# A change to a kernel

A Trainium2 kernel in raw Bass. Each change is traced through the code before it is run; then its result is given, and at the end why.

## The inputs

From the reference program:

~~~python
kernel_name = 'mk_adaln_ffn_d2_seqx_r4_f7fab0'
~~~

The reference program's inputs, by name, type and shape:

~~~text
x: float32 [8, 256, 256]
itok_B_0_2: int32 [8]
itok_B_0_8: int32 [8]
L0_cond_Wi0: float32 [5, 256, 1024]
L0_cond_Wi1: float32 [5, 256, 1024]
L0_cond_Wo: float32 [5, 1024, 256]
L0_cond_sWi0: float32 [256, 1024]
L0_cond_sWi1: float32 [256, 1024]
L0_cond_sWo: float32 [1024, 256]
L0_cond_g0: float32 [512, 256]
L0_cond_g1: float32 [256, 2]
L0_ffn_ln_gamma: float32 [256]
L0_ffn_ln_beta: float32 [256]
L0_ffn_router_w: float32 [8, 256]
L0_ffn_gate_up_w: float32 [8, 1024, 256]
L0_ffn_down_w: float32 [8, 256, 512]
L1_cond_W1: float32 [10, 256, 64]
L1_cond_b1: float32 [10, 64]
L1_cond_W2: float32 [10, 64, 256]
L1_cond_b2: float32 [10, 256]
L1_cond_gamma: float32 [10, 256]
L1_cond_beta: float32 [10, 256]
L1_ffn_w1: float32 [1024, 256]
L1_ffn_b1: float32 [1024]
L1_ffn_w2: float32 [256, 1024]
L1_ffn_b2: float32 [256]
~~~

## The kernel

This version passes the check below. Parts that the changes do not touch are left out, as marked.

~~~python
from contextlib import ExitStack
import numpy as np
import concourse.bass as bass
from concourse import mybir
P = 128
F32, F16, BF16, I32 = mybir.dt.float32, mybir.dt.float16, mybir.dt.bfloat16, mybir.dt.int32
ALU = mybir.AluOpType
ACT = mybir.ActivationFunctionType
AX = mybir.AxisListType.X
SX, SW = 16.0, 1024.0
SH = 256.0
SN, SE, SHE = 8.0, 256.0, 64.0
MAGIC = 1.5 * 2.0 ** 23
# ... lines 14 to 20 left out
def linker(eng, sem, base=0):
# ... lines 22 to 31 left out
def build(nc, x, xT, itokA, itokC, Wi0, Wi1, Wo, sWi0, sWi1, sWo, g0, g1T, gamma0, beta0, routerT, guT, dnT,
          cW1, cb1T, cW2, cb2, cgammaT, cbetaT, w1T, b1T, w2T, b2, out, stop=None):
    NB, S, D = x.shape
    TOK = NB * S
    NT = TOK // P
    TB = S // P
    KD = D // P
    NEA, _, F = Wi0.shape
# ... lines 40 to 45 left out
    NL, _, A = cW1.shape
# ... lines 47 to 49 left out
    assert (D, F, S, FE, NBLK % UNR) == (256, 1024, 256, 512, 0)
# ... lines 51 to 53 left out
    with ExitStack() as ctx:
# ... lines 55 to 60 left out
        xb_sb = sb("xb_sb", [P, TB, D])
# ... lines 62 to 65 left out
        gelu_g = sb("gelu_g", [P, 2, S])
        hid = sb("hid", [P, 2, S])
        hid_hl = sb("hid_hl", [P, 2, 2, 2, S], F16)
        S_out = sb("S_out", [P, TB, D])
        E_out = sb("E_out", [P, TB, D])
        XN = sb("XN", [P, TB, D])
        xnT = sb("xnT", [P, KD, S])
# ... lines 73 to 77 left out
        ident = sb("ident", [P, P])
        upper = sb("upper", [P, P])
        ones = sb("ones", [P, P])
        iota_row = sb("iota_row", [P, P])
        iota_p = sb("iota_p", [P, 1])
# ... lines 83 to 87 left out
        tiny = sb("tiny", [P, 64])
        gT = tiny[:, 0:4]
        logit2, mx1, dl2, ex2 = tiny[0:1, 4:6], tiny[0:1, 6:7], tiny[0:1, 8:10], tiny[0:1, 10:12]
        sm1, rs1, w2row, ebase = tiny[0:1, 12:13], tiny[0:1, 13:14], tiny[0:1, 14:16], tiny[0:1, 16:18]
        wbc, rstd, vpe = tiny[:, 18:20], tiny[:, 20:22], tiny[:, 22:24]
        mhalf, eps2 = tiny[:, 24:26], tiny[:, 42:44]
        mv = tiny[:, 26:30].rearrange("p (t s) -> p t s", t=2)
        bst = tiny[:, 30:42].rearrange("p (t s) -> p t s", t=2)
# ... lines 96 to 112 left out
        pD = halves[1][:, 0:2, :]
# ... lines 114 to 129 left out
        consts, dve_link, pool_link = sem("consts"), sem("dve_link"), sem("pool_link")
# ... lines 131 to 172 left out
        with nc.Block() as blk:
            @blk.sync
            def _(sp):
# ... lines 176 to 227 left out
                def store_xn(g):
                    sp.wait_ge(res_done, g + 1)
                    sp.dma_start(res_dram.rearrange("(b t p) d -> p b t d", t=TB, p=P)[:, bass.ds(g, 1)],
                                 xb_sb[:, :, :]).then_inc(res_stored, 16)
                    sp.wait_ge(xn_ready, g + 1)
                    sp.dma_start(xn_dram.rearrange("(b t p) d -> p b t d", t=TB, p=P)[:, bass.ds(g, 1)],
# ... lines 234 to 250 left out
            def _(pool):
                link = linker(pool, consts)
                link(nc.gpsimd.memset(ident[:, :], 0.0))
                link(nc.gpsimd.memset(ones[:, :], 1.0))
                link(nc.gpsimd.memset(tiny[:, 16:26], -0.5))
                link(nc.gpsimd.memset(ebase, float(np.e)))
                link(nc.gpsimd.memset(eps2, 1e-5))
                link(nc.gpsimd.affine_select(out=ident[:, :], in_=ident[:, :], compare_op=ALU.not_equal, fill=1.0,
                                             base=0, pattern=[[-1, P]], channel_multiplier=1))
                link(nc.gpsimd.affine_select(out=upper[:, :], in_=ones[:, :], compare_op=ALU.is_gt, fill=0.0,
# ... lines 261 to 263 left out
                link(nc.gpsimd.iota(iota_p[:, :], pattern=[[1, 1]], base=0, channel_multiplier=1,
# ... lines 265 to 269 left out
                def gate(g):
                    lk = linker(pool, pool_link, g * POOL_LINKS)
                    pool.wait_ge(dlt_done, g + 1)
                    nc.gpsimd.tensor_tensor(ex2, ebase, dl2, ALU.pow).then_inc(ex_done, 1)
                    pool.wait_ge(y_done, g + 1)
                    pool.wait_ge(xb_in, g * 16 + 16)
                    xb = xb_sb[:, :, :]
                    nc.gpsimd.tensor_tensor(xb, xb, XN[:, :, :], ALU.add).then_inc(res_done, 1)
                    pool.wait_ge(bn_done, g + 1)
                    lk(nc.gpsimd.tensor_tensor(vpe, mv[:, :, 1], eps2, ALU.add))
                    nc.gpsimd.tensor_tensor(rstd, vpe, mhalf, ALU.pow).then_inc(rstd_done, 1)
                    pool.wait_ge(nrm_done, g + 1)
                    gb = gam[:, :].unsqueeze(1).to_broadcast([P, TB, D])
                    bb = bet[:, :].unsqueeze(1).to_broadcast([P, TB, D])
                    lk(nc.gpsimd.tensor_tensor(XN[:, :, :], XN[:, :, :], gb, ALU.mult))
                    nc.gpsimd.tensor_tensor(XN[:, :, :], XN[:, :, :], bb, ALU.add).then_inc(xn_ready, 1)
                    assert lk.n[0] == POOL_LINKS
                gate(0)
                with pool.Fori(1, NB) as g:
                    gate(g)
            @blk.scalar
            def _(act):
                def early(n):
                    src, hi, lo, scale, arrived = early_piece(n)
                    act.wait_ge(arrived, 32 if arrived in x_in else 16)
                    nc.scalar.activation(hi, src, ACT.Copy, scale=scale).then_inc(early_hi, 1)
                def iteration(i):
                    first = isinstance(i, int) and i == 0
                    for p in range(NP):
                        n = i * NP + p
                        q = p % 2
                        act.wait_ge(up_done, n + 1)
                        if not (first and p == 0):
                            act.wait_ge(h_done, n)
                        nc.scalar.activation(gelu_g[:, :, :], pG[q][:, :].rearrange("p (c s) -> p c s", c=2),
                                             ACT.Gelu_apprx_tanh, scale=1.0 / (SX * SW)).then_inc(gelu_done, 1)
                        for m in EARLY_OF[p] if first else []:
                            early(m)
                        for u in PIECES[p]:
                            src, hi, lo, scale, b, loads = conv_piece(u, i)
                            act.wait_ge(buf_in[b], loads * 16)
                            if u == 0 and not first:
                                act.wait_ge(up_done, i * NP)
                            if u == 4 and not first:
                                act.wait_ge(dn_done, i * NP)
                            if u == 6 and first:
                                act.wait_ge(early_lo, len(EARLY))
                            nc.scalar.activation(hi, src, ACT.Copy, scale=scale).then_inc(conv_hi, 1)
                        act.wait_ge(h_done, n + 1)
# ... lines 319 to 324 stand in the diff
                with act.Fori(1, NB) as i:
                    iteration(i)
            @blk.vector
            def _(dve):
                held = dve.alloc_register("held_dve")
                def early(n):
                    src, hi, lo, scale, arrived = early_piece(n)
                    dve.wait_ge(early_hi, n + 1)
                    nc.vector.scalar_tensor_tensor(lo, src, scale, hi, ALU.mult, ALU.subtract).then_inc(early_lo, 1)
                for n in range(PRO):
                    early(n)
                dve.wait_ge(gate_in, 48)
                dve.wait_ge(consts, 10)
                def evac(dst, count):
                    dve.wait_ge(dn_done, count)
                    nc.vector.tensor_scalar(dst[:, :, :], pD[:, :, 0:D], 1.0 / (SH * SW), None,
                                            ALU.mult).then_inc(ev_done, 1)
                def gate(slot, g, lk):
                    if slot == 1:
                        dve.wait_ge(gt_done, g + 1)
                        nc.vector.tensor_copy(gT, pR[:, 0:4]).then_inc(gTc_done, 1)
                    if slot == 2:
                        dve.wait_ge(hg_done, g + 1)
                        for j in range(2):
                            lk(nc.vector.scalar_tensor_tensor(junk_row, pR[0:1, 0:D], 0.0, g1_row[:, j, :],
                                                              ALU.max, ALU.mult, accum_out=logit2[:, j:j + 1]))
                        lk(nc.vector.tensor_reduce(mx1, logit2, AX, ALU.max))
                        nc.vector.tensor_scalar(dl2, logit2, mx1, None, ALU.subtract).then_inc(dlt_done, 1)
                    if slot == 3:
                        dve.wait_ge(ex_done, g + 1)
                        lk(nc.vector.tensor_reduce(sm1, ex2, AX, ALU.add))
                        lk(nc.vector.reciprocal(rs1, sm1))
                        nc.vector.tensor_scalar(w2row, ex2, rs1, None, ALU.mult).then_inc(w_done, 1)
                    if slot == 4:
                        dve.wait_ge(wb_done, g + 1)
                        lk(nc.vector.tensor_copy(wbc, pR[:, 0:2]))
                        lk(nc.vector.tensor_scalar(S_out[:, :, :], S_out[:, :, :], wbc[:, 1:2], None, ALU.mult))
                        dve.wait_ge(xb_in, g * 16 + 16)
                        nc.vector.scalar_tensor_tensor(XN[:, :, :], E_out[:, :, :], wbc[:, 0:1], S_out[:, :, :],
                                                       ALU.mult, ALU.add).then_inc(y_done, 1)
                    if slot == 5:
                        dve.wait_ge(y_done, g + 1)
                        lk(nc.vector.bn_stats(bst[:, 0, :], XN[:, 0, :]))
                        lk(nc.vector.bn_stats(bst[:, 1, :], XN[:, 1, :]), held, (consts, 10))
                        lk(nc.vector.bn_aggr(mv[:, 0, :], bst[:, 0, :]), held, (consts, 10))
                        nc.vector.bn_aggr(mv[:, 1, :], bst[:, 1, :]).then_inc(bn_done, 1)
                    if slot == 6:
                        dve.wait_ge(rstd_done, g + 1)
                        dve.wait_ge(res_done, g + 1)
                        dve.wait_ge(bn_done, g + 1)
                        for t in range(TB):
                            r = nc.vector.tensor_scalar(XN[:, t, :], XN[:, t, :], mv[:, t, 0:1], rstd[:, t:t + 1],
                                                        ALU.subtract, ALU.mult)
                        r.then_inc(nrm_done, 1)
                    if slot == 7:
                        dve.wait_ge(xnt_done, g + 1)
                        nc.vector.tensor_copy(xnT[:, :, :], pM[:, :].rearrange("p (k s) -> p k s", k=KD)).then_inc(xnTc_done, 1)
                    if slot == 8:
                        dve.wait_ge(log_done, g + 1)
                        nc.vector.tensor_scalar(LG[:, bass.ds(g * TB, TB), :],
                                                pM[:, 0:TB * E].rearrange("p (t e) -> p t e", t=TB),
                                                1e4, -1e4, ALU.min, ALU.max).then_inc(lg_done, 1)
                def iteration(i):
                    first = isinstance(i, int) and i == 0
                    second = isinstance(i, int) and i == 1
                    lk = linker(dve, dve_link, (i - 1) * DVE_LINKS)
                    for p in range(NP):
                        n = i * NP + p
                        q = p % 2
                        if p == LAG and not first:
                            evac(E_out, i * NP)
                        if p == PAIRS + LAG:
                            if not first:
                                dve.wait_ge(y_done, i)
                            evac(S_out, i * NP + PAIRS)
                        dve.wait_ge(gelu_done, n + 1)
                        if not (first and p == 0):
                            dve.wait_ge(hl_done, n)
                        nc.vector.scalar_tensor_tensor(hid[:, :, :], pL[q][:, :].rearrange("p (c s) -> p c s", c=2),
                                                       SH / (SX * SW), gelu_g[:, :, :],
                                                       ALU.mult, ALU.mult).then_inc(h_done, 1)
                        for m in EARLY_OF[p] if first else []:
                            early(m)
                        for u in PIECES[p]:
                            src, hi, lo, scale, b, loads = conv_piece(u, i)
                            dve.wait_ge(conv_hi, i * NCONV + u + 1)
                            nc.vector.scalar_tensor_tensor(flat3(lo), src, scale, flat3(hi),
                                                           ALU.mult, ALU.subtract).then_inc(conv_lo, 1)
                        dve.wait_ge(hh_done, n + 1)
                        nc.vector.tensor_tensor(hid_hl[:, q, 1], hid[:, :, :], hid_hl[:, q, 0],
                                                ALU.subtract).then_inc(hl_done, 1)
                        if not first:
                            if p in SLOTS_OF_LAST:
                                gate(SLOTS_OF_LAST[p], i - 1, lk)
                            if p in SLOTS_BEFORE and not second:
                                gate(SLOTS_BEFORE[p], i - 2, lk)
                SLOTS_OF_LAST = {2: 1, 3: 2, 4: 3, 5: 4, 6: 5, 7: 6}
                SLOTS_BEFORE = {1: 7, 3: 8}
                iteration(0)
                iteration(1)
                with dve.Fori(2, NB) as i:
# ... lines 426 to 434 stand in the diff
                def up(i, p):
                    q, s = p % 2, p // PAIRS
                    n = i * NP + p
                    if not (isinstance(i, int) and i == 0 and p < 2):
                        pe.wait_ge(h_done, n - 1)
                    if p == PAIRS:
                        pe.wait_ge(conv_lo, i * NCONV + 4)
                    tok = bass.ds(i * S, S)
                    for c in range(2):
                        f = slice((2 * (p % PAIRS) + c) * P, (2 * (p % PAIRS) + c + 1) * P)
                        for bank, j in ((pG[q], 0), (pL[q], 2)):
                            o = bank[:, c * S:(c + 1) * S]
                            wh, wl = ffn_w(s, j), ffn_w(s, j + 1)
                            for k in range(KD):
                                nc.tensor.matmul(o, wh[:, k, f], XTh[:, k, tok], start=(k == 0), stop=False)
                                nc.tensor.matmul(o, wh[:, k, f], XTl[:, k, tok], start=False, stop=False)
                                last = nc.tensor.matmul(o, wl[:, k, f], XTh[:, k, tok], start=False,
                                                        stop=(k == KD - 1))
                    last.then_inc(up_done, 1)
                def down(i, p):
                    q, s = p % 2, p // PAIRS
                    n = i * NP + p
                    pe.wait_ge(hl_done, n + 1)
                    if p == 0 and not (isinstance(i, int) and i == 0):
                        pe.wait_ge(ev_done, i * 2)
                    if p == PAIRS:
                        pe.wait_ge(ev_done, i * 2 + 1)
                        pe.wait_ge(conv_lo, i * NCONV + 6)
                    woh, wol = ffn_w(s, 4), ffn_w(s, 5)
                    for t in range(TB):
                        ts = slice(t * P, (t + 1) * P)
                        for c in range(2):
                            f = 2 * (p % PAIRS) + c
                            hh, hl = hid_hl[:, q, 0, c, ts], hid_hl[:, q, 1, c, ts]
                            nc.tensor.matmul(pD[:, t, 0:D], hh, woh[:, f, :],
                                             start=(p % PAIRS == 0 and c == 0), stop=False)
                            nc.tensor.matmul(pD[:, t, 0:D], hh, wol[:, f, :], start=False, stop=False)
                            last = nc.tensor.matmul(pD[:, t, 0:D], hl, woh[:, f, :], start=False,
                                                    stop=(p % PAIRS == PAIRS - 1 and c == 1))
                    last.then_inc(dn_done, 1)
                def gate(step, g):
                    if step == "columns":
                        pe.wait_ge(ev_done, g * 2 + 2)
                        for c in range(2 * KD):
                            src = (E_out if c < KD else S_out)[0:1, 0, (c % KD) * P:(c % KD + 1) * P]
                            last = nc.tensor.matmul(pR[:, c:c + 1], src, ones[0:1, 0:1], start=True, stop=True)
                        last.then_inc(gt_done, 1)
                    if step == "hidden":
                        pe.wait_ge(gTc_done, g + 1)
                        for c in range(2 * KD):
                            last = nc.tensor.matmul(pR[0:1, 0:D], gT[:, c:c + 1], g0_sb[:, c, :],
                                                    start=(c == 0), stop=(c == 2 * KD - 1))
                        last.then_inc(hg_done, 1)
                    if step == "weights":
                        pe.wait_ge(w_done, g + 1)
                        nc.tensor.matmul(pR[:, 0:2], ones[0:1, :], w2row, start=True, stop=True).then_inc(wb_done, 1)
                    if step == "transpose":
                        pe.wait_ge(xn_ready, g + 1)
                        for t in range(TB):
                            for k in range(KD):
                                last = nc.tensor.transpose(pM[:, k * S + t * P:k * S + (t + 1) * P],
                                                           XN[:, t, k * P:(k + 1) * P], ident[:, :])
                        last.then_inc(xnt_done, 1)
                    if step == "logits":
                        pe.wait_ge(xnTc_done, g + 1)
                        for t in range(TB):
                            for k in range(KD):
                                last = nc.tensor.matmul(pM[:, t * E:(t + 1) * E], xnT[:, k, t * P:(t + 1) * P],
                                                        rw_sb[:, k, :], start=(k == 0), stop=(k == KD - 1))
                        last.then_inc(log_done, 1)
                def iteration(i):
                    first = isinstance(i, int) and i == 0
                    second = isinstance(i, int) and i == 1
                    for p in range(NP):
                        if first and p in (0, 2):
                            pe.wait_ge(early_lo, PRO + len(EARLY_OF[0]) * (p // 2))
                        up(i, p)
                        if p >= LAG:
                            if first and p - LAG in (0, 2):
                                pe.wait_ge(early_lo, PRO + 3 + (p - LAG) // 2)
                            down(i, p - LAG)
                        elif not first:
                            down(i - 1, NP - LAG + p)
                        if not first:
                            if p in GATE_OF_LAST:
                                gate(GATE_OF_LAST[p], i - 1)
                            if p in GATE_BEFORE and not second:
                                gate(GATE_BEFORE[p], i - 2)
                GATE_OF_LAST = {2: "columns", 3: "hidden", 5: "weights"}
                GATE_BEFORE = {1: "transpose", 3: "logits"}
                pe.wait_ge(consts, 10)
                iteration(0)
                pe.wait_ge(gate_in, 48)
                iteration(1)
                with pe.Fori(2, NB) as i:
# ... lines 530 to 538 stand in the diff
        blk_vals = ffn_area[:, 12 * nw // 2:12 * nw // 2 + 2 * NA * 3 * NBLK].bitcast(F32).rearrange(
            "p (a v j) -> p a v j", a=NA, v=3)
        work = stage[:, :, :].rearrange("p a b -> p (a b)")
        NTE = NT * E
        def tile_of(n, dt=F32):
            v = work[:, n * NTE:(n + 1) * NTE]
            return v if dt == F32 else v.bitcast(dt)
        def te(ap):
            return ap.rearrange("p (t e) -> p t e", e=E)
        d_t, ex_t, p_t, eq_t, oh = te(tile_of(0)), te(tile_of(1)), te(tile_of(2)), te(tile_of(3)), [
            te(tile_of(4)), te(tile_of(5))]
        M_t, cum, pos_t = te(tile_of(6)), [te(tile_of(7)), te(tile_of(8))], te(tile_of(9))
        tot_t = te(tile_of(10))
        sm = tile_of(11)
        m16, s16, r16 = sm[:, 0:NT], sm[:, NT:2 * NT], sm[:, 2 * NT:3 * NT]
        gate2 = sm[:, 64:64 + NA].rearrange("p (r t) -> p r t", r=TOPK)
        k16 = sm[:, 3 * NT:4 * NT]
        sn = tile_of(12)
        nb_f, nb_raw, start_f = sn[:, 0:E], sn[:, E:2 * E], sn[:, 2 * E:3 * E]
        bend = [sn[:, 3 * E:4 * E], sn[:, 4 * E:5 * E]]
        nb_i = tile_of(13, I32)[:, 0:E]
        POS = tile_of(14)[:, 0:NA]
        pos_i, blk_i, row_i = (tile_of(15, I32)[:, n * NA:(n + 1) * NA] for n in range(3))
        blk_f, row_f, dest_f = (tile_of(16)[:, n * NA:(n + 1) * NA] for n in range(3))
        tab = work[:, 17 * NTE:17 * NTE + 3 * NBLK].rearrange("p (v j) -> p v j", v=3)
        un_t = tile_of(18)[:, 0:NBLK]
        pad_row = tile_of(18)[:, 64:64 + NBLK]
        be_cmp = work[0:1, 19 * NTE:19 * NTE + NBLK * E].rearrange("p (j e) -> p j e", e=E)
        be_f = work[0:1, 22 * NTE:22 * NTE + NBLK]
        dest_i = xb_sb[:, 0, 0:NBLK].bitcast(I32)
        tok_i = xb_sb[:, 0, 64:64 + NBLK].bitcast(I32)
        gate_silu = xb_sb[:, 0, 128:128 + NBLK]
        gate_up_s = xb_sb[:, 0, 192:192 + NBLK]
        be_i = xb_sb[0:1, 1, 0:NBLK].bitcast(I32)
        tok_col = xb_sb[:, 1, 64:64 + UNR].bitcast(I32)
        dest_col = xb_sb[:, 1, 80:80 + UNR].bitcast(I32)
        shift_done, exp_done, mask_done, prefix_done, slots_done, vals_done, table_done, dest_ready = (
            sem(n) for n in ("shift_done", "exp_done", "mask_done", "prefix_done", "slots_done",
# ... lines 577 to 582 left out
        with nc.Block() as blk:
# ... lines 584 to 590 left out
            def _(act):
                act.wait_ge(shift_done, 1)
                nc.scalar.activation(ex_t, d_t, ACT.Exp).then_inc(exp_done, 1)
                nc.scalar.activation(tiny[:, 52:53], iota_p[:, :], ACT.Silu)
# ... lines 595 to 673 left out
            def _(pe):
# ... lines 675 to 677 left out
                nc.tensor.matmul(pL[0][:, 0:NTE], ones[:, :], m, start=True, stop=True).then_inc(prefix_done, 1)
# ... lines 679 to 702 left out
        base = 2 * UNR * D
        per = KD * A + D + 2 * KD
        aRows = adapt[:, base:base + NB * per].rearrange("p (b v) -> p b v", b=NB)
        aW1 = aRows[:, :, 0:KD * A].rearrange("p b (k a) -> p b k a", k=KD)
        aW2 = aRows[0:A + 1, :, KD * A:KD * A + D]
        aGam = aRows[:, :, KD * A + D:KD * A + D + KD]
        aBet = aRows[:, :, KD * A + D + KD:per]
        base += NB * per
        aB1 = adapt[0:A, base:base + NB]
        base += NB
        RB = 4
        rr = adapt[:, base:base + RB * TOPK * TB * D].rearrange("p (q r t d) -> p q r t d", q=RB, r=TOPK, t=TB)
        base += RB * TOPK * TB * D
        x2T = adapt[:, base:base + KD * S].rearrange("p (k s) -> p k s", k=KD)
        base += KD * S
        aH = adapt[0:A + 1, base:base + S]
        assert base + S <= 12 * nw // 2, (base + S, 12 * nw // 2)
# ... lines 720 to 722 left out
        b1_sb = tiny[:, 44:44 + FC]
# ... lines 724 to 740 left out
        def top_of(dve, link, bank, n, top, diag, t_done, d_ready):
            dve.wait_ge(t_done, 1)
            link(nc.vector.tensor_reduce(top, bank[0:n, 0:P], AX, ALU.max))
            nc.vector.tensor_scalar(diag, ident[0:n, 0:n], top, None, ALU.mult).then_inc(d_ready, 1)
        def step_of(dve, link, bank, n, full, step, inv, d_done):
            dve.wait_ge(d_done, 1)
            link(nc.vector.tensor_copy(full, bank[:, P:P + n]))
            link(nc.vector.tensor_scalar(step, full, 1e-6, 1.0 / 127.0, ALU.max, ALU.mult))
            link(nc.vector.reciprocal(inv, step))
        def turn_max(pe, part, bank, n, t_ready, t_done):
            pe.wait_ge(t_ready, 1)
            nc.tensor.transpose(bank[0:n, 0:P], part, ident[:, :]).then_inc(t_done, 1)
        def spread_max(pe, diag, bank, n, d_ready, d_done):
            pe.wait_ge(d_ready, 1)
            nc.tensor.matmul(bank[:, P:P + n], ones[0:n, :], diag, start=True, stop=True).then_inc(d_done, 1)
        with nc.Block() as blk:
            @blk.gpsimd
            def _(pool):
                held = pool.alloc_register("held_pool")
                def gather(i, u, links, wait=True):
# ... lines 761 to 764 left out
                    hold(pool, held, mix_link, links, (consts, 10))
                    nc.gpsimd.indirect_dma_start(xg[u], None, xn_dram, bass.IndirectOffsetOnAxis(
                        ap=tok_col[:, u:u + 1], axis=0)).then_inc(xg_in[u], 16)
                def scatter(i, u, links):
# ... lines 769 to 773 left out
                    hold(pool, held, out_ready, j + 1, (consts, 10))
# ... lines 775 to 813 left out
            def _(sp):
                with sp.Fori(0, NB) as b:
# ... lines 816 to 818 left out
                    sp.dma_start(aW1[:, at], cW1[one, :, :].rearrange("l (k p) a -> p l k a", p=P)).then_inc(adapt_in, 16)
                    sp.dma_start(aW2[0:A, at, :], cW2[one, :, :].rearrange("l a d -> a l d")).then_inc(adapt_in, 16)
                    sp.dma_start(aW2[A:A + 1, at, :], cb2[one, :].unsqueeze(0)).then_inc(adapt_in, 16)
                    sp.dma_start(aB1[:, at], cb1T[one, :, :].rearrange("l a o -> (l a) o")).then_inc(adapt_in, 16)
# ... lines 823 to 832 left out
            def _(dve):
# ... lines 834 to 837 left out
                def emit(i, u):
# ... lines 839 to 841 left out
                    nc.vector.tensor_scalar(orow[u], pD[:, 0, 0:D], 1.0 / (SHE * SE), None,
# ... lines 843 to 880 left out
            def _(pe):
                def transpose_x(i, u):
# ... lines 883 to 885 left out
                    for k in range(KD):
                        last = nc.tensor.transpose(pX[:, k * P:(k + 1) * P], xg[u][:, k * P:(k + 1) * P], ident[:, :])
# ... lines 888 to 902 left out
                def transpose_h(j):
# ... lines 904 to 906 left out
                    for k in range(KE):
                        last = nc.tensor.transpose(pH[:, k * P:(k + 1) * P], hm[:, k * P:(k + 1) * P], ident[:, :])
                    last.then_inc(ht_done, 1)
                def down(i, u):
# ... lines 911 to 915 left out
                    for k in range(KE):
                        wh = DNh[:, k, bass.ds(e, 1), :].rearrange("p e d -> p (e d)")
                        wl = DNl[:, k, bass.ds(e, 1), :].rearrange("p e d -> p (e d)")
                        o = pD[:, 0, 0:D]
# ... lines 920 to 960 left out
        b2s = bet[:, :]
        rows_in = [sem(f"rows_in{q}") for q in range(RB)]
        rows_used, t2_done, t2c_done, m1_done, relu_done, m2_done, pre_done, pre_link = (sem(n) for n in (
            "rows_used", "t2_done", "t2c_done", "m1_done", "relu_done", "m2_done", "pre_done", "pre_link"))
        sum_done, bn2_done, rstd2_done, nmr_done, nrm2_done, t3_done, t3c_done, max_done, cp_link = (sem(n) for n in (
            "sum_done", "bn2_done", "rstd2_done", "nmr_done", "nrm2_done", "t3_done", "t3c_done", "max_done", "cp_link"))
        one_row = sem("one_row")
        pT2, pA, pT3 = pR, pG[1], pG[0]
        with nc.Block() as blk:
            @blk.sync
            def _(sp):
                rank_rows = moe_dram[0:TOPK * TOK, :].rearrange("(r b t p) d -> p b r t d", r=TOPK, t=TB, p=P)
                for b in range(NB):
                    if b >= RB:
                        sp.wait_ge(rows_used, b - RB + 1)
                    for r in range(TOPK):
                        sp.dma_start(rr[:, b % RB, r], rank_rows[:, b, r]).then_inc(rows_in[b % RB], 16)
            @blk.gpsimd
            def _(pool):
                lk = linker(pool, cp_link)
                nc.gpsimd.memset(aH[A:A + 1, :], 1.0).then_inc(one_row, 1)
                pool.wait_ge(one_row, 1)
                def add_rows(b):
                    q = b % RB
                    pool.wait_ge(rows_in[q], 32 * (b // RB + 1))
                    nc.gpsimd.tensor_tensor(rr[:, q, 0], rr[:, q, 0], rr[:, q, 1], ALU.add).then_inc(sum_done, 1)
                for b in range(3):
                    add_rows(b)
                for b in range(NB):
                    if b + 3 < NB:
                        add_rows(b + 3)
                    t = slice(b * TB, (b + 1) * TB)
                    pool.wait_ge(bn2_done, b + 1)
                    lk(nc.gpsimd.tensor_tensor(rstd_all[:, t], mvv[:, t, 1], eps2, ALU.add))
                    nc.gpsimd.tensor_tensor(rstd_all[:, t], rstd_all[:, t], mhalf, ALU.pow).then_inc(rstd2_done, 1)
            @blk.scalar
            def _(act):
# ... lines 998 to 1014 stand in the diff
                        for n in range(b * TB, (b + 1) * TB):
                            last = nc.scalar.activation(X3[:, n, :], X3[:, n, :], ACT.Identity,
                                                        bias=nmr_all[:, n:n + 1], scale=rstd_all[:, n:n + 1])
                        last.then_inc(nrm2_done, 1)
                    b = step - 3
                    if 0 <= b < NB:
                        act.wait_ge(t3_done, b + 1)
                        for k in range(KD):
                            last = nc.scalar.activation(x3T[:, k, b * S:(b + 1) * S], pT3[:, k * S:(k + 1) * S],
                                                        ACT.Identity, bias=aBet[:, b, k:k + 1], scale=aGam[:, b, k:k + 1])
                        last.then_inc(t3c_done, 1)
            @blk.vector
            def _(dve):
                v = nc.vector
                st = stats[:, :].rearrange("p (n s) -> p n s", s=6)
                for step in range(-1, NB + 4):
                    b = step + 1
                    if b < NB:
                        dve.wait_ge(sum_done, b + 1)
                        t = slice(b * TB, (b + 1) * TB)
                        v.tensor_tensor(X[:, t, :], X[:, t, :], rr[:, b % RB, 0], ALU.add).then_inc(rows_used, 1)
                    b = step - 1
                    if 0 <= b < NB:
                        t = slice(b * TB, (b + 1) * TB)
                        dve.wait_ge(m2_done, b + 1)
                        dve.wait_ge(rows_used, b + 1)
                        v.tensor_tensor(X3[:, t, :], pD[:, :, 0:D], X[:, t, :], ALU.add).then_inc(pre_done, 1)
                        dve.wait_ge(pre_done, b + 1)
                        for n in range(b * TB, (b + 1) * TB):
                            v.bn_stats(st[:, n, :], X3[:, n, :]).then_inc(pre_link, 1)
                        for n in range(TB):
                            dve.wait_ge(pre_link, b * TB + n + 1)
                            last = v.bn_aggr(mvv[:, b * TB + n, :], st[:, b * TB + n, :])
                        last.then_inc(bn2_done, 1)
                    b = step - 2
                    if 0 <= b < NB:
                        t = slice(b * TB, (b + 1) * TB)
                        dve.wait_ge(rstd2_done, b + 1)
                        dve.wait_ge(bn2_done, b + 1)
                        v.scalar_tensor_tensor(nmr_all[:, t], mvv[:, t, 0], -1.0, rstd_all[:, t],
                                               ALU.mult, ALU.mult).then_inc(nmr_done, 1)
                    b = step - 4
                    if 0 <= b < NB:
                        dve.wait_ge(t3c_done, b + 1)
                        v.tensor_reduce(amax[:, b:b + 1], x3T[:, :, b * S:(b + 1) * S], mybir.AxisListType.XY, ALU.max,
                                        apply_absolute_value=True).then_inc(max_done, 1)
# ... lines 1061 to 1068 stand in the diff
                            pe.wait_ge(t2c_done, b)
                        for t in range(TB):
                            for k in range(KD):
# ... lines 1072 to 1095 stand in the diff
                        if b:
                            pe.wait_ge(t3c_done, b)
                        for t in range(TB):
                            for k in range(KD):
# ... lines 1100 to 1105 stand in the diff
        CH = TOK // NCH
        d_link, xt_rdy, xt_dn, xd_rdy, xd_dn = (sem(n) for n in ("d_link", "xt_rdy", "xt_dn", "xd_rdy", "xd_dn"))
        s1_done, r1_done, q1_done, mm1_done, g_done, gmax_done = (sem(n) for n in (
            "s1_done", "r1_done", "q1_done", "mm1_done", "g_done", "gmax_done"))
        ht_rdy, ht_dn, hd_rdy, hd_dn, s2_done, b2_done, z_done, rh_done, qh_act, qh_dve, acc_done, o_done, out_stored = (
            sem(n) for n in ("ht_rdy", "ht_dn", "hd_rdy", "hd_dn", "s2_done", "b2_done", "z_done", "rh_done",
                             "qh_act", "qh_dve", "acc_done", "o_done", "out_stored"))
        act_chunks = [1, 3, 5]
        acc = [halves[t // 8][:, (t % 8) // 2, (t % 2) * D:(t % 2 + 1) * D] for t in range(NT)]
        ob = [gelu_g[:, :, :], hid[:, :, :]]
        with nc.Block() as blk:
            @blk.sync
            def _(sp):
                o_rows = out.rearrange("b (t p) d -> p b t d", p=P)
                for b in range(NB):
                    sp.wait_ge(o_done, b + 1)
                    sp.dma_start(o_rows[:, b], X3[:, b * TB:(b + 1) * TB, :]).then_inc(out_stored, 16)
                sp.wait_ge(out_stored, 16 * NB)
            @blk.gpsimd
            def _(pool):
                pool.wait_ge(b2_done, 1)
                for b in range(NB):
                    xb = X[:, b * TB:(b + 1) * TB, :]
# ... lines 1129 to 1134 stand in the diff
                                         bias=-MAGIC).then_inc(q1_done, 1)
                act.wait_ge(s1_done, 1)
                for f in range(FC):
                    act.wait_ge(mm1_done, f + 1)
                    nc.scalar.activation(h_all[:, f, :], halves[f % 2][:, :, :].rearrange("p b n -> p (b n)"), ACT.Gelu,
                                         bias=b1s[:, f:f + 1], scale=s1).then_inc(g_done, 1)
                for n, f in enumerate(act_chunks):
                    act.wait_ge(rh_done, f + 1)
                    nc.scalar.activation(hq[:, f, :], h_all[:, f, :], ACT.Copy, bias=-MAGIC).then_inc(qh_act, 1)
            @blk.vector
            def _(dve):
                v = nc.vector
                lk = linker(dve, d_link)
                v.tensor_reduce(xmax, amax[:, 0:NB], AX, ALU.max).then_inc(xt_rdy, 1)
                top_of(dve, lk, pR, 1, xtop[0:1], xdiag[0:1], xt_dn, xd_rdy)
                step_of(dve, lk, pR, 1, xall, xstep, xinv, xd_dn)
                for c in range(NCH):
                    xc = x3T[:, :, c * CH:(c + 1) * CH]
                    v.tensor_scalar(xc, xc, xinv, MAGIC, ALU.mult, ALU.add).then_inc(r1_done, 1)
                lk(v.tensor_tensor(s1, xstep, wstep[:, 0:1], ALU.mult))
                v.tensor_scalar(b1s, b1_sb, s1, None, ALU.mult).then_inc(s1_done, 1)
                for f in range(FC):
                    dve.wait_ge(g_done, f + 1)
                    lk(v.tensor_reduce(amax[:, NB + f:NB + f + 1], h_all[:, f, :], AX, ALU.max, apply_absolute_value=True))
                v.tensor_reduce(hmax, amax[:, NB:NB + FC], AX, ALU.max).then_inc(ht_rdy, 1)
                top_of(dve, lk, pR, 1, htop[0:1], hdiag[0:1], ht_dn, hd_rdy)
                step_of(dve, lk, pR, 1, hall, hstep, hinv, hd_dn)
                def to_grid(f):
                    v.tensor_scalar(h_all[:, f, :], h_all[:, f, :], hinv, MAGIC, ALU.mult, ALU.add).then_inc(rh_done, 1)
                to_grid(0)
                lk(v.tensor_tensor(s2, hstep, wstep[:, 1:2], ALU.mult))
                v.tensor_scalar(b2s, b2_sb, s2, None, ALU.mult).then_inc(b2_done, 1)
                for f in range(FC):
                    if f + 1 < FC:
                        to_grid(f + 1)
                    if f not in act_chunks:
                        dve.wait_ge(rh_done, f + 1)
                        v.tensor_scalar(hq[:, f, :], h_all[:, f, :], MAGIC, None, ALU.subtract).then_inc(qh_dve, 1)
                for b in range(NB):
                    dve.wait_ge(acc_done, b + 1)
                    dve.wait_ge(z_done, b + 1)
                    bank = halves[b // 4][:, b % 4, :].rearrange("p (t d) -> p t d", t=TB)
                    v.scalar_tensor_tensor(X3[:, b * TB:(b + 1) * TB, :], bank, s2, X[:, b * TB:(b + 1) * TB, :],
                                           ALU.mult, ALU.add).then_inc(o_done, 1)
            @blk.tensor
            def _(pe):
# ... lines 1181 to 1212 left out
                for b in range(NB):
                    for f in range(FC - 3, FC):
                        for t in range(b * TB, (b + 1) * TB):
                            last = second(t, f)
                    last.then_inc(acc_done, 1)
def kernel(**inputs):
# ... lines 1219 to 1224 left out
    def columns(name):
        return np.ascontiguousarray(host(name).reshape(host(name).shape[0], -1, P).transpose(0, 2, 1))
    arrays = {
# ... lines 1228 to 1235 left out
        "cgammaT": columns("L1_cond_gamma"), "cbetaT": columns("L1_cond_beta"),
# ... lines 1237 to 1246 left out
~~~

## The check

Each version is built for the chip and then run in the instruction-level simulator with its race detector on. The run must end, and the outputs must be finite and agree with the reference within bounds. A version can fail by a data race, a semaphore race, a deadlock, NaN or inf, wrong values, a read of memory that it has not written, or a refusal by the build. The simulator fills memory that was never written with NaN and refuses most reads of bytes that still belong to an earlier tile.

## Change 1, to the kernel above

~~~diff
--- before.py
+++ after.py
@@ -319,6 +319,8 @@
                         if not (first and p < 2):
                             act.wait_ge(dn_done, n - 1)
                         nc.scalar.activation(hid_hl[:, q, 0], hid[:, :, :], ACT.Copy).then_inc(hh_done, 1)
+                act.wait_ge(consts, 3)
+                nc.scalar.activation(tiny[:, 52:53], ident[:, 0:1], ACT.Gelu_apprx_tanh)
                 for n in range(PRO):
                     early(n)
                 iteration(0)
@@ -426,9 +428,11 @@
                     iteration(i)
                 evac(E_out, NB * NP)
                 lk = linker(dve, dve_link, (NB - 1) * DVE_LINKS)
+                gate(1, NB - 1, lk)
                 gate(7, NB - 2, lk)
+                gate(2, NB - 1, lk)
                 gate(8, NB - 2, lk)
-                for slot in range(1, 9):
+                for slot in range(3, 9):
                     gate(slot, NB - 1, lk)
             @blk.tensor
             def _(pe):
@@ -530,9 +534,11 @@
                     iteration(i)
                 for p in range(LAG):
                     down(NB - 1, NP - LAG + p)
+                gate("columns", NB - 1)
                 gate("transpose", NB - 2)
+                gate("hidden", NB - 1)
                 gate("logits", NB - 2)
-                for step in ("columns", "hidden", "weights", "transpose", "logits"):
+                for step in ("weights", "transpose", "logits"):
                     gate(step, NB - 1)
         NA = TOPK * NT
         onehot_slot = xt_area[:, :].bitcast(F32).rearrange("p (a m) -> p a m", a=NA)
@@ -998,17 +1004,19 @@
                 nc.scalar.activation(w1q, w1_in, ACT.Copy, bias=-MAGIC)
                 for n, part in enumerate(w2q):
                     nc.scalar.activation(part, w2_in[:, n * 4:(n + 1) * 4, :], ACT.Copy, bias=-MAGIC)
-                for step in range(NB + 3):
+                for step in range(-1, NB + 3):
                     b = step
+                    if 0 <= b < NB:
+                        act.wait_ge(m1_done, b + 1)
+                        if b:
+                            act.wait_ge(m2_done, b)
+                        nc.scalar.activation(aH[0:A, :], pA[0:A, 0:S], ACT.Relu, bias=aB1[:, b:b + 1]).then_inc(relu_done, 1)
+                    b = step + 1
                     if b < NB:
                         act.wait_ge(t2_done, b + 1)
                         if b:
                             act.wait_ge(m1_done, b)
                         nc.scalar.activation(x2T, pT2.rearrange("p (k s) -> p k s", k=KD), ACT.Copy).then_inc(t2c_done, 1)
-                        act.wait_ge(m1_done, b + 1)
-                        if b:
-                            act.wait_ge(m2_done, b)
-                        nc.scalar.activation(aH[0:A, :], pA[0:A, 0:S], ACT.Relu, bias=aB1[:, b:b + 1]).then_inc(relu_done, 1)
                     b = step - 2
                     if 0 <= b < NB:
                         act.wait_ge(nmr_done, b + 1)
@@ -1061,8 +1069,17 @@
             @blk.tensor
             def _(pe):
                 pe.wait_ge(one_row, 1)
-                for step in range(NB + 3):
+                for step in range(-1, NB + 3):
                     b = step
+                    if 0 <= b < NB:
+                        pe.wait_ge(t2c_done, b + 1)
+                        if b:
+                            pe.wait_ge(relu_done, b)
+                        for k in range(KD):
+                            last = nc.tensor.matmul(pA[0:A, 0:S], aW1[:, b, k, :], x2T[:, k, :],
+                                                    start=(k == 0), stop=(k == KD - 1))
+                        last.then_inc(m1_done, 1)
+                    b = step + 1
                     if b < NB:
                         pe.wait_ge(rows_used, b + 1)
                         if b:
@@ -1072,24 +1089,6 @@
                                 last = nc.tensor.transpose(pT2[:, k * S + t * P:k * S + (t + 1) * P],
                                                            X[:, b * TB + t, k * P:(k + 1) * P], ident[:, :])
                         last.then_inc(t2_done, 1)
-                    b = step - 1
-                    if 0 <= b < NB:
-                        pe.wait_ge(relu_done, b + 1)
-                        if b:
-                            pe.wait_ge(pre_done, b)
-                        for t in range(TB):
-                            last = nc.tensor.matmul(pD[:, t, 0:D], aH[:, t * P:(t + 1) * P], aW2[:, b, :],
-                                                    start=True, stop=True)
-                        last.then_inc(m2_done, 1)
-                    b = step
-                    if b < NB:
-                        pe.wait_ge(t2c_done, b + 1)
-                        if b:
-                            pe.wait_ge(relu_done, b)
-                        for k in range(KD):
-                            last = nc.tensor.matmul(pA[0:A, 0:S], aW1[:, b, k, :], x2T[:, k, :],
-                                                    start=(k == 0), stop=(k == KD - 1))
-                        last.then_inc(m1_done, 1)
                     b = step - 3
                     if 0 <= b < NB:
                         pe.wait_ge(nrm2_done, b + 1)
@@ -1100,6 +1099,15 @@
                                 last = nc.tensor.transpose(pT3[:, k * S + t * P:k * S + (t + 1) * P],
                                                            X3[:, b * TB + t, k * P:(k + 1) * P], ident[:, :])
                         last.then_inc(t3_done, 1)
+                    b = step
+                    if 0 <= b < NB:
+                        pe.wait_ge(relu_done, b + 1)
+                        if b:
+                            pe.wait_ge(pre_done, b)
+                        for t in range(TB):
+                            last = nc.tensor.matmul(pD[:, t, 0:D], aH[:, t * P:(t + 1) * P], aW2[:, b, :],
+                                                    start=True, stop=True)
+                        last.then_inc(m2_done, 1)
         if stop == "C":
             return
         NCH = 4
@@ -1129,6 +1137,7 @@
                     nc.gpsimd.tensor_tensor(xb, xb, b2s.unsqueeze(1).to_broadcast([P, TB, D]), ALU.add).then_inc(z_done, 1)
             @blk.scalar
             def _(act):
+                nc.scalar.activation(tiny[:, 52:53], iota_p[:, :], ACT.Gelu)
                 for c in range(NCH):
                     act.wait_ge(r1_done, c + 1)
                     nc.scalar.activation(x3q[:, :, c * CH:(c + 1) * CH], x3T[:, :, c * CH:(c + 1) * CH], ACT.Copy,
~~~

### Trace

**1. Hunks, in order.**
- a) ScalarE prologue, first block: new `act.wait_ge(consts, 3)` and a Gelu_apprx_tanh activation that reads `ident[:, 0:1]` and writes `tiny[:, 52:53]`.
- b) VectorE tail: `gate(1, NB-1)` now precedes `gate(7, NB-2)`, and `gate(2, NB-1)` precedes `gate(8, NB-2)`. It touches pR, pM, gT, logit2, dl2, xnT, LG.
- c) TensorE tail: "columns" and "hidden" of NB-1 are interleaved with "transpose" and "logits" of NB-2.
- d) ScalarE adapter loop: starts at -1, Relu of step before the copy of step+1. It touches aH, x2T, pA, pT2.
- e) TensorE adapter loop, three hunks: order becomes m1(step), t2(step+1), t3(step-3), m2(step).
- f) Last block: ScalarE activation Gelu, reads `iota_p`, writes `tiny[:, 52:53]`.

**2. Hunk a, what does `consts` = 3 mean?** GpSimd makes `link = linker(pool, consts)` with base 0 and issues, in order:
- 1: `memset(ident[:, :], 0.0)`
- 2: `memset(ones[:, :], 1.0)`
- 3: `memset(tiny[:, 16:26], -0.5)`
- 4: `memset(ebase, float(np.e))`
- 5: `memset(eps2, 1e-5)`
- 6: `affine_select(out=ident[:, :], in_=ident[:, :], ...)`

The body of `linker` is left out. Its use, and the waits for `consts, 10` elsewhere, agree with one increment per linked instruction. At value 3 the ident memset has completed, so the new read finds written bytes. NaN from unwritten memory is excluded.

**3. Is the read of `ident[:, 0:1]` ordered against the second writer of those bytes?** Instruction 6 rewrites all 128 columns of `ident`, column 0 included, with fill 1.0 on the diagonal. A safe reader must either finish before instruction 6 starts or start after it completes. The second would need `consts` at 6 or more; the new wait asks for 3. The first would need GpSimd to wait on something ScalarE increments after its activation. The new activation carries no `then_inc`, so no semaphore can report its completion. Between 3 and 6 GpSimd has only two small memsets and its own links. ScalarE and GpSimd are separate engines with their own instruction streams, and the Trainium skill (the architecture overview) says they synchronise only through semaphores. The read and the affine_select's write are therefore unordered: a write-after-read hazard on `ident[:, 0:1]`.

**4. Does anything implicit order them?** ScalarE stands at the start of its stream in this block when it meets the wait. It may be released at 3, 4, 5 or 6, depending on arrival. A block boundary cannot help, since both accesses are inside the same `nc.Block()`. The value read is junk either way, as column 52 is only a destination for loading a table. That makes the numbers harmless but leaves the two accesses overlapping on the same bytes. The race stands.

**5. Hunk a, the write and the semaphore.** The memset of `tiny[:, 16:26]`, `ebase` at 16:18 and `eps2` at 42:44 miss column 52. `bst` ends at 42. `b1_sb` is `tiny[:, 44:44 + FC]`; FC is in lines left out, and it is filled in a later block. The wait for 3 is met only by the chain of GpSimd links, whose increments come in order, so this is not a semaphore race.

**6. Hunks b and c, can the tails deadlock?** TensorE: columns(NB-1) waits `ev_done` 2·NB, which `evac(E_out, NB * NP)` supplies just before `gate(1, ...)`. transpose(NB-2) waits `xn_ready` NB-1, and GpSimd reaches it after slot 6 of NB-2 at p = 7 of the last loop trip. hidden waits `gTc_done` NB from VectorE's first tail gate. logits waits `xnTc_done` NB-1 from gate 7. VectorE waits in turn for `gt_done` NB, `xnt_done` NB-1, `hg_done` NB, `log_done` NB-1, each issued by TensorE in that same order. No cycle forms.

**7. Do the tail buffers collide?** pM takes KD·S = 2·256 fp32, 2 KiB, one bank; pR as `pT2` is reshaped to the same 512 values, another full bank. VectorE's read of pR beside the transpose into pM therefore uses different banks. hidden overwrites pR only after `gTc_done`. Slots 1, 7 and 8 make no links, so `lk` counts in slots 2, 3, 4 and 5 keep their order and values. XN of NB-1 is written in slot 4, after gate 7 has waited for the transpose reading NB-2.

**8. Hunks d and e, first trips.** Step -1: t2(0) on `rows_used` 1; ScalarE copies x2T. Step 0: m1(0) on `t2c_done` 1; Relu(0) on `m1_done` 1; t2(1) on `rows_used` 2 and `t2c_done` 1; the copy for 1 waits `m1_done` 1, protecting x2T; m2(0) waits `relu_done` 1. Step 1: m1(1) waits `t2c_done` 2 and `relu_done` 1, protecting pA; Relu(1) waits `m2_done` 1, protecting aH; m2(1) waits `pre_done` 1, protecting pD.

**9. Middle and last trips.** Step 4: t3(1) waits `nrm2_done` 2, produced by ScalarE in its step 3, which needs `nmr_done` 2 from VectorE step 3, where pre(2) needs `m2_done` 3 from TensorE step 2. m2(4) waits `pre_done` 4, VectorE step 4, needing `m2_done` 4 from step 3 and `sum_done` 6. GpSimd adds rows for 5 in its loop trip 2, after `bn2_done` 2. All point backwards. At step NB-1, b = NB skips t2 and m2(NB-1) still runs; step NB+2 gives t3(NB-1). No count is lost.

**10. Hunk f.** `iota_p` was written in the first block and is not rewritten in any printed line. Column 52 is written only by ScalarE here. No printed reader exists.

**11. Weighing.** The reordered loops keep their guards. The prologue warm-up is the fault: `wait_ge(consts, 3)` releases a read of `ident[:, 0:1]` while `affine_select(out=ident...)`, instruction 6, is still to come, with nothing ordering the pair on any schedule. It lies at the start of the first block, so it would be met first. The forecast is a data race reported between ScalarE's activation and GpSimd's affine_select on `ident`.

Verdict before the run: it fails with a data race (chance of passing: 10 in 100).

### Result

The version failed with a data race.

~~~text
RaceCondition: Single-core race (core 0)
WRITE(ident) without proper synchronization with prior op READ(ident) which is Activation instruction #1, but this WRITE is only synchronized with Activation instructions through #0.
Prior Instruction I-278 : ACT Activation wait:S[consts]>=3 out=[dt.float32@tiny_set+52:[[64, 128], [1, 1]]] in=[dt.float32@ident_set:[[128, 128], [1, 1]], 0, 1, 0] func=ActivationFunctionType.Gelu_apprx_tanh 
Current Instruction I-217 :  PL TensorScalarAffineSelect out=[dt.float32@ident_set:[[128, 128], [1, 128]]] in=[R[Pool_val_1065353216_218], dt.float32@ident_set:[[128, 128], [1, 128]]] base=0 pattern=[[-1, 128]] channel_multiplier=1 compare_op=AluOpType.not_equal fill_value=nan  update:S[consts]++1
~~~

## Why change 1 failed

Another version passed the same check. Against the failing version:

~~~diff
--- before.py
+++ after.py
@@ -319,8 +319,8 @@
                         if not (first and p < 2):
                             act.wait_ge(dn_done, n - 1)
                         nc.scalar.activation(hid_hl[:, q, 0], hid[:, :, :], ACT.Copy).then_inc(hh_done, 1)
-                act.wait_ge(consts, 3)
-                nc.scalar.activation(tiny[:, 52:53], ident[:, 0:1], ACT.Gelu_apprx_tanh)
+                act.wait_ge(consts, 2)
+                nc.scalar.activation(tiny[:, 52:53], ones[:, 0:1], ACT.Gelu_apprx_tanh)
                 for n in range(PRO):
                     early(n)
                 iteration(0)
~~~

The new prologue in the ScalarE stream waits `act.wait_ge(consts, 3)` and then reads `ident[:, 0:1]`. GpSimd links, in order: memset of `ident` (1), `ones` (2), `tiny[:, 16:26]` (3), `ebase` (4), `eps2` (5), then `affine_select(out=ident[:, :], ...)` (6). At 3 only the first writer of `ident` is covered. The sixth instruction rewrites every column, and nothing makes it wait for the activation.

The message names this pair: I-278, Activation #1, reads, and I-217 writes while synchronised with Activations only through #0. It is a write after an unordered read. The rule comes from the architecture page of the Trainium skill: separate engines are ordered only by semaphores.

The repair reads `ones[:, 0:1]` after `consts` reaches 2, the count of its memset. No printed line rewrites `ones`, so the overlap is gone. This is a cure, not a silenced check.

On a chip the printed code points to no damage (not run). The read cannot alter `ident`, the activation sees finite values before or after the rewrite, and its result goes to `tiny[:, 52:53]`, which no printed line reads. Only the checker objects.

The trace in hindsight. The forecast was right. Step 3 decided it by setting the wait value 3 against link 6, the second writer of `ident`.

Step 3 also overstates: "no semaphore can report its completion". The activation has no increment of its own, but ScalarE is a strict FIFO, and the passing kernel relies on a last activation's increment, as with `nrm2_done`. A later `early_hi` could report it; GpSimd takes no such wait before I-217, which the message confirms.

Step 2 rested on the left-out body of `linker`; the message shows I-217 updating `consts` by 1. Step 7 took pR and pM as different banks though their definitions are left out. The passing version keeps the reordered tails and adapter loops, which settles their doubts for the simulator only.

To carry over. When a dummy activation that warms a table borrows a constant as input, list every writer of that constant: the wait must cover the last one, or each later writer must be ordered after the activation's completion, or an input with a single writer must be used. Finding only that the bytes are already written does not rule out a later rewrite.
